# A change to a kernel

A Trainium2 kernel in Tile for eight cores. Each change is traced through the code before it is run; then its result is given, and at the end why.

## The inputs

From the reference program:

~~~python
kernel_name = 'mk_adj_preln_d4_adj_r2_604ab9'
~~~

The reference program's inputs, by name, type and shape, before any split over the cores:

~~~text
x: bfloat16 [4096, 128]
adj: bfloat16 [4096, 4096]
L0_gnn_W: bfloat16 [128, 128]
L0_gnn_b: bfloat16 [128]
L0_gnn_gamma: bfloat16 [128]
L0_gnn_beta: bfloat16 [128]
L1_gnn_W: bfloat16 [128, 128]
L1_gnn_b: bfloat16 [128]
L2_gnn_W: bfloat16 [128, 128]
L2_gnn_B: bfloat16 [128]
L2_gnn_mu: bfloat16 [1]
L2_gnn_sigma: bfloat16 [1]
L3_gnn_weight: bfloat16 [128, 128]
L3_gnn_bias: bfloat16 [128]
~~~

## The kernel

This version passes the check below.

~~~python
import math
from contextlib import ExitStack
import concourse.bass as bass
from concourse import mybir
BF = mybir.dt.bfloat16
F32 = mybir.dt.float32
ACT = mybir.ActivationFunctionType
ALU = mybir.AluOpType
AX = mybir.AxisListType
def input_shard_spec():
    a = ("core_a", "core_b", "hbm")
    return {"x": (a, None), "adj": (a, None)}
def kernel(tc, ins, outs):
    nc = tc.nc
    adj, out = ins["adj"], outs[0]
    G = [list(range(8))]
    with ExitStack() as es:
        pool = es.enter_context(tc.sbuf_pool(name="sb", bufs=1))
        st = es.enter_context(tc.sbuf_pool(name="st", bufs=3))
        ps = es.enter_context(tc.psum_pool(name="ps", bufs=2))
        def T(shape, dt, name, tag=None):
            return pool.tile(shape, dt, name=name, tag=tag or name)
        xn = T([128, 4, 128], BF, "xn")
        nc.sync.dma_start(out=xn[:], in_=ins["x"][:, :].rearrange("(p t) f -> p t f", t=4))
        W = [T([128, 128], BF, n) for n in ["L0_gnn_W", "L1_gnn_W", "L2_gnn_W", "L3_gnn_weight"]]
        nc.scalar.dma_start(out=W[0][:], in_=ins["L0_gnn_W"][:, :])
        b0 = T([128, 128], BF, "b0")
        nc.scalar.dma_start(out=b0[:], in_=bass.AP(ins["L0_gnn_b"], 0, [[0, 128], [1, 128]]))
        nc.scalar.preload_act_table_set("natural_log_exp_and_others")
        raw = [[T([128, 1024], BF, f"raw{t}{c}") for c in range(4)] for t in range(4)]
        adjv = adj[:, :].rearrange("(p t) c -> t p c", t=4)
        for t in range(4):
            for c in range(4):
                nc.sync.dma_start(out=raw[t][c][:], in_=adjv[t][:, c * 1024:(c + 1) * 1024])
        B2 = T([128, 128], BF, "B2")
        musg = T([128, 2], BF, "musg")
        cols = T([128, 3], BF, "cols")
        b3 = T([1, 128], BF, "b3")
        nc.sync.dma_start(out=musg[:, 0:1], in_=bass.AP(ins["L2_gnn_mu"], 0, [[0, 128], [1, 1]]))
        nc.sync.dma_start(out=musg[:, 1:2], in_=bass.AP(ins["L2_gnn_sigma"], 0, [[0, 128], [1, 1]]))
        for k, n in enumerate(["L0_gnn_gamma", "L0_gnn_beta", "L1_gnn_b"]):
            nc.sync.dma_start(out=cols[:, k:k + 1], in_=bass.AP(ins[n], 0, [[1, 128], [1, 1]]))
        for k, n in enumerate(["L1_gnn_W", "L2_gnn_W", "L3_gnn_weight"]):
            nc.sync.dma_start(out=W[k + 1][:], in_=ins[n][:, :])
        nc.sync.dma_start(out=B2[:], in_=bass.AP(ins["L2_gnn_B"], 0, [[0, 128], [1, 128]]))
        nc.sync.dma_start(out=b3[:], in_=bass.AP(ins["L3_gnn_bias"], 0, [[128, 1], [1, 128]]))
        pid = nc.vector.partition_id()
        wz = T([128, 512], BF, "wz")
        nc.vector.memset(wz[:], 0.0)
        ident = T([128, 128], BF, "ident")
        nc.gpsimd.memset(ident[:], 1.0)
        nc.gpsimd.affine_select(out=ident[:], in_=ident[:], pattern=[[-1, 128]], compare_op=ALU.is_equal,
                                fill=0.0, base=0, channel_multiplier=1)
        odiv = T([128, 1], BF, "odiv")
        nc.gpsimd.memset(odiv[:], 1.0 / 128)
        mhalf = T([128, 4], F32, "mhalf")
        nc.gpsimd.memset(mhalf[:], -0.5)
        tiny = T([128, 1], F32, "tiny")
        nc.gpsimd.memset(tiny[:], 1e-12)
        ones = T([128, 128], BF, "ones")
        nc.gpsimd.memset(ones[:], 1.0)
        cen = T([128, 128], BF, "cen")
        nc.vector.tensor_scalar(cen[:], ident[:], -1.0 / 128, None, ALU.add)
        nid = T([128, 128], BF, "nid")
        nc.vector.tensor_scalar(nid[:], ident[:], -1.0, 1.0, ALU.mult, ALU.add)
        bid = T([128, 128], BF, "bid")
        nc.vector.tensor_scalar(bid[:], ident[:], 1e30, None, ALU.mult)
        at = [T([128, 32, 128], BF, f"at{b}") for b in range(4)]
        S = [T([128, 32, 128], BF, f"S{b}") for b in range(4)]
        bnst = T([128, 4, 6], F32, "bnst")
        bnall = T([128, 8, 24], F32, "bnall")
        ev0 = [e[:, h] for e in [T([128, 2, 8, 128], BF, f"ev0{h}", tag=f"evo{h}") for h in range(2)] for h in range(2)]
        def bcst(cc, s, dst, src):
            inc = cc.remote_dma_broadcast_einops(dst, src, remote_sem=s, repeat="R p f -> S p R f")
            cc.wait_inc(s, inc, acquire=[dst])
        def blk(b):
            return slice(b * 128, (b + 1) * 128)
        class Plan:
            now, act, aq, late = 0.0, 0.0, [], []
        P = Plan()
        P.aq, P.late = [], []
        def later(t, fn):
            P.late.append((t, len(P.late), fn))
        def flush(t):
            while True:
                due = [e for e in P.late if e[0] <= t]
                if due:
                    e = min(due)
                    P.late[P.late.index(e)] = (1e9, e[1], None)
                    e[2]()
                    continue
                if P.aq and max(P.act, P.aq[0][0]()) <= t:
                    ready, cost, fn = P.aq.pop(0)
                    P.act = max(P.act, ready()) + cost
                    fn(P.act)
                    continue
                break
        def until(ok):
            t = P.now
            while not ok():
                t += 0.1
                flush(t)
        def step(dt):
            P.now += dt
            flush(P.now)
        xT = T([128, 512], BF, "xT")
        res = [xT]
        def ln_blk(b, Wl, emit, tag="m", onact=False, cent=None):
            lnp = ps.tile([128, 512], F32, name="lnp", tag=tag, bufs=1 if tag[0] == "a" else 2)
            xs = st.tile([128, 128], BF, name="xs")
            sq = st.tile([128, 128], BF, name="sq")
            hh = st.tile([128, 128], BF, name="hh")
            rst = st.tile([128, 1], F32, name="rst")
            rr = list(res)
            cc_ = lnp[:, 0:128]
            def p0():
                if cent is not None:
                    del rr[:2]
                for k, r in enumerate(rr):
                    nc.tensor.matmul(lnp[:, 0:128], lhsT=cen[:], rhs=r[:, blk(b)], start=k == 0, stop=k == len(rr) - 1)
            def p1():
                if onact:
                    nc.scalar.activation(sq[:], cc_, ACT.Square)
                    nc.scalar.activation(hh[:], cc_, ACT.Relu)
                    return
                if cent is None:
                    nc.vector.tensor_copy(xs[:], cc_)
                else:
                    nc.vector.tensor_tensor(xs[:], cc_, cent[:, blk(b)], ALU.add)
                nc.vector.tensor_tensor(sq[:], xs[:], xs[:], ALU.mult)
                nc.vector.tensor_scalar(hh[:], xs[:], 0.0, None, ALU.max)
            def p2():
                nc.tensor.matmul(lnp[:, 256:257], lhsT=sq[:], rhs=odiv[:], start=True, stop=True)
                nc.tensor.matmul(lnp[:, 128:256], lhsT=hh[:], rhs=Wl[:], start=True, stop=True)
            def p3():
                nc.vector.tensor_scalar(rst[:], lnp[:, 256:257], 1e-5, None, ALU.add)
                nc.gpsimd.tensor_tensor(rst[:], rst[:], mhalf[:, 0:1], ALU.pow)
            def p4():
                emit(lnp[:, 128:256], rst)
            return p0, p1, p2, p3, p4
        es.enter_context(tc.manual_schedule(engines={mybir.EngineType.PE, mybir.EngineType.DVE,
                                                     mybir.EngineType.Activation, mybir.EngineType.Pool}))
        colf = T([128, 3], F32, "colf")
        hb1 = T([128, 1], F32, "hb1")
        msf = T([128, 2], F32, "msf")
        gc = T([128, 4], F32, "gc")
        gd = T([128, 3], F32, "gd")
        def consts():
            g = nc.gpsimd
            nc.vector.reciprocal(msf[:], musg[:])
            g.tensor_copy(colf[:], cols[:])
            g.tensor_scalar(hb1[:], colf[:, 2:3], 0.5, None, ALU.mult)
            g.tensor_scalar(gd[:, 0:1], msf[:, 1:2], 0.5 ** 0.5, None, ALU.mult)
            g.tensor_scalar(gc[:, 1:2], msf[:, 0:1], 2.0, None, ALU.mult)
            g.tensor_scalar(gc[:, 2:3], gd[:, 0:1], -1.0, gd[:, 0:1], ALU.mult, ALU.mult)
            g.tensor_scalar(gc[:, 3:4], gc[:, 2:3], msf[:, 0:1], msf[:, 0:1], ALU.mult, ALU.mult)
            g.tensor_scalar(gd[:, 2:3], gc[:, 3:4], math.log(2 / math.pi ** 0.5), None, ALU.add)
            g.tensor_scalar(gd[:, 1:2], gd[:, 0:1], -1.0, msf[:, 0:1], ALU.mult, ALU.mult)
        PB = [0, 2, 3, 1]
        u = [T([128, 4096], F32, f"u{b}") for b in range(4)]
        flat = [[m[b][:].rearrange("p a b -> p (a b)") for b in range(4)] for m in (at, S)]
        def bmask(b, h):
            sl = slice(h * 2048, h * 2048 + 2048)
            nc.vector.tensor_scalar(flat[1][b][:, sl], flat[0][b][:, sl], 0.5, 1e30, ALU.is_ge, ALU.mult)
            if h == 0:
                return
            d = flat[1][b][:, bass.ds(pid * 512 + b * 128, 128)]
            nc.vector.tensor_tensor(d, d, bid[:], ALU.add)
        def mhalf_(b, h):
            sl = slice(h * 2048, h * 2048 + 2048)
            nc.vector.tensor_scalar(flat[1][b][:, sl], flat[0][b][:, sl], 0.5, None, ALU.is_lt)
        def mask(b, done=False):
            if not done:
                nc.vector.tensor_scalar(flat[1][b][:], flat[0][b][:], 0.5, None, ALU.is_lt)
            d = flat[1][b][:, bass.ds(pid * 512 + b * 128, 128)]
            nc.vector.tensor_tensor(d, d, nid[:], ALU.mult)
        def pre(h, n=1, eng=nc.gpsimd):
            sl = slice(h * 256, (h + n) * 256)
            s_ = flat[1][PB[3]][:, sl]
            eng.tensor_tensor(s_, s_, flat[0][PB[3]][:, sl], ALU.mult)
        def lnop(k, n=2):
            nc.scalar.activation(chunk(u, k, n), chunk(flat[1 if k >= 12 else 0], k, n), ACT.Ln, bias=tiny[:])
        CH = 1024
        nmul = [0] * 16
        def chunk(m, k, n=1):
            b, c = PB[k // 4], k % 4
            return m[b][:, c * CH:(c + n) * CH]
        def ebuf(k, n=1):
            b, c = PB[k // 4], k % 4
            v = u[b][:].bitcast(BF).rearrange("p (c h x) -> p c h x", c=4, h=2)
            return v[:, c:c + n, 0, :]
        seen = set()
        def uop(k, n=2):
            seen.update(("u", k + i) for i in range(n))
            x = chunk(u, k, n)
            nc.scalar.activation(x, x, ACT.Exp, scale=-1.0)
        def qop(k):
            assert ("u", k) in seen
            seen.add(("q", k))
            x = chunk(u, k)
            nc.vector.scalar_tensor_tensor(x, x, gc[:, 1:2], x, ALU.subtract, ALU.mult)
        def eop(k, n=2, gauss=False):
            assert all(("u" if gauss else "q", k + i) in seen for i in range(n)), k
            seen.update(("e", k + i) for i in range(n))
            x = chunk(u, k, n).rearrange("p (c x) -> p c x", c=n)
            y = ebuf(k, n)
            if k < 4 or k >= 12:
                y = chunk(flat[1], k, n).rearrange("p (c x) -> p c x", c=n)
                for i in range(n):
                    nmul[k + i] = 2
            if gauss:
                nc.scalar.activation(y, x, ACT.Derivative_Erf, scale=gd[:, 0:1], bias=gd[:, 1:2])
            else:
                nc.scalar.activation(y, x, ACT.Exp, scale=gc[:, 2:3], bias=gd[:, 2:3])
        def mul(k):
            assert ("e", k) in seen, k
            s_ = chunk(flat[1], k)
            nc.vector.tensor_tensor(s_, s_, ebuf(k)[:, 0, :], ALU.mult)
            nmul[k] = 2
        def badd(k, h):
            assert ("q", k) in seen, k
            sl = slice(h * 512, h * 512 + 512)
            x = chunk(u, k)[:, sl]
            nc.gpsimd.tensor_tensor(x, x, chunk(flat[1], k)[:, sl], ALU.add)
        def pmul(k, h, eng=nc.gpsimd):
            assert ("e", k) in seen, k
            s_ = chunk(flat[1], k)[:, h * 512:(h + 1) * 512]
            eng.tensor_tensor(s_, s_, ebuf(k)[:, 0, h * 512:(h + 1) * 512], ALU.mult)
            nmul[k] += 1
        dn = T([128, 4], F32, "dn")
        d3 = T([128, 4], F32, "d3")
        d3m = T([128, 4], F32, "d3m")
        s0n = T([128, 4, 128], F32, "s0n")
        mine0 = [T([128, 128], BF, f"mine0{b}") for b in range(4)]
        dbc = T([128, 512], F32, "dbc")
        y0 = T([128, 512], F32, "y0")
        with tc.collective(replica_groups=G, shared_outs=ev0 + [bnall[:]], sems=5) as cc:
            def warm(n, tag="acc3"):
                wp = ps.tile([128, 512], F32, name="wp", tag=tag, bufs=1 if tag[0] == "a" else 2)
                for _ in range(n):
                    nc.tensor.matmul(wp[:], lhsT=wz[:, 0:128], rhs=wz[:], start=True, stop=True)
            warm(6)
            xps = ps.tile([128, 512], BF, name="xps", tag="m")
            for t in range(4):
                nc.tensor.transpose(xps[:, blk(t)], xn[:, t, :], ident[:])
            nc.vector.tensor_copy(xT[:], xps[:])
            warm(2)
            lx = ps.tile([128, 512], F32, name="lnp", tag="m")
            nc.tensor.matmul(lx[:], lhsT=cen[:], rhs=xT[:], start=True, stop=True)
            sq0 = T([128, 512], BF, "sq0", tag="r1")
            hh0 = T([128, 512], BF, "hh0", tag="r2")
            rst0 = T([128, 4], F32, "rst0")
            nc.scalar.activation(sq0[:], lx[:], ACT.Square)
            nc.scalar.activation(hh0[:], lx[:], ACT.Relu)
            def tchunk(b, c):
                n = b * 4 + c
                tp = ps.tile([128, 8, 128], BF, name="tp", tag="m" if n >= 5 and n % 3 == 2 else "tp")
                for k in range(8):
                    rr, q = k // 4, k % 4
                    nc.tensor.transpose(tp[:, k, :], raw[b][c][:, rr * 512 + q:(rr + 1) * 512:4], ident[:])
                nc.vector.tensor_copy(at[b][:, c * 8:(c + 1) * 8, :], tp[:])
            def rchunk(b, c):
                for k in range(c * 8, c * 8 + 8):
                    nc.tensor.matmul(rsps[:, b:b + 1], lhsT=at[b][:, k, :], rhs=ones[:, 0:1], start=k == 0, stop=k == 31)
            def rsum(b):
                nc.vector.tensor_scalar(dn[:, b:b + 1], rsps[:, b:b + 1], 1e-6, None, ALU.add)
                nc.gpsimd.tensor_tensor(dn[:, b:b + 1], dn[:, b:b + 1], mhalf[:, 0:1], ALU.pow)
            def rsend(b):
                nc.vector.tensor_scalar(mine0[b][:], s0n[:, b, :], dn[:, b:b + 1], None, ALU.mult)
                bcst(cc, cc.sems[b], ev0[b], mine0[b][:])
            def rdiag(b):
                nc.gpsimd.tensor_scalar(dg[:, blk(b)], ident[:], dn[:, b:b + 1], None, ALU.mult)
                nc.gpsimd.tensor_copy(dhi[:, blk(b)], dg[:, blk(b)])
                nc.gpsimd.tensor_tensor(dlo[:, blk(b)], dg[:, blk(b)], dhi[:, blk(b)], ALU.subtract)
            def rdbc(b):
                nc.tensor.matmul(dps[:, blk(b)], lhsT=ones[:], rhs=dhi[:, blk(b)], start=True, stop=False)
                nc.tensor.matmul(dps[:, blk(b)], lhsT=ones[:], rhs=dlo[:, blk(b)], start=False, stop=True)
            def rd3():
                nc.vector.tensor_scalar(d3[:], rsps[:, 0:4], 1.0, 1e-30, ALU.add, ALU.max)
                nc.vector.tensor_scalar(d3m[:], rsps[:, 0:4], 1.0, 0.0, ALU.add, ALU.is_gt)
            acc = {}
            def unit0(q, b):
                if q == 0:
                    acc[b] = ps.tile([128, 128], F32, name=f"acc{b}", bufs=1)
                for r in range(8):
                    nc.tensor.matmul(acc[b][:], lhsT=ev0[q][:, r, :], rhs=at[b][:, r * 4 + q, :],
                                     start=q == 0 and r == 0, stop=q == 3 and r == 7)
            tchunk(0, 0)
            lnop(0, 1)
            warm(1)
            pv0 = ps.tile([128, 512], F32, name="lnp", tag="m")
            for b in range(4):
                nc.tensor.matmul(pv0[:, b:b + 1], lhsT=sq0[:, blk(b)], rhs=odiv[:], start=True, stop=True)
            nc.vector.tensor_scalar(rst0[:], pv0[:, 0:4], 1e-5, None, ALU.add)
            nc.gpsimd.tensor_tensor(rst0[:], rst0[:], mhalf[:], ALU.pow)
            pw0 = ps.tile([128, 512], F32, name="lnp", tag="m")
            for b in range(4):
                nc.tensor.matmul(pw0[:, blk(b)], lhsT=hh0[:, blk(b)], rhs=W[0][:], start=True, stop=True)
            rsps = ps.tile([128, 512], F32, name="lnp", tag="m")
            dps = ps.tile([128, 512], F32, name="dps", tag="acc3", bufs=1)
            dg = T([128, 512], F32, "dg", tag="rn")
            dhi = T([128, 512], BF, "dhi")
            dlo = T([128, 512], BF, "dlo")
            sops = {12: [lambda: lnop(4)], 13: [lambda: lnop(6), lambda: uop(4), lambda: uop(6)],
                    17: [lambda: lnop(8), lambda: lnop(10), lambda: uop(8), lambda: uop(10)]}
            units = {15: [(0, 0)], 17: [(0, 1), (0, 2), (1, 0), (1, 1)]}
            for k in range(1, 18):
                b, c = divmod(k, 4)
                if k < 16:
                    tchunk(b, c)
                if k == 1:
                    for j in range(4):
                        nc.scalar.activation(s0n[:, j, :], pw0[:, blk(j)], ACT.Copy, scale=rst0[:, j:j + 1])
                        nc.gpsimd.tensor_tensor(s0n[:, j, :], s0n[:, j, :], b0[:], ALU.add)
                    lnop(1, 1)
                if k == 3:
                    lnop(2)
                    uop(0)
                    uop(2)
                b2, c2 = divmod(k - 2, 4)
                if k >= 2:
                    rchunk(b2, c2)
                    if c2 == 3:
                        rsum(b2)
                    if c2 == 0 and b2 > 0:
                        rsend(b2 - 1)
                    if c2 == 1 and 0 < b2 < 3:
                        rdiag(b2 - 1)
                    if c2 == 3 and 0 < b2 < 3:
                        rdbc(b2 - 1)
                for e in units.get(k, []):
                    unit0(*e)
                for fn in sops.get(k, []):
                    fn()
            bmask(PB[0], 0)
            rsend(3)
            mask(PB[3])
            rdiag(2)
            rdiag(3)
            bmask(PB[0], 1)
            consts()
            for h in range(5):
                pre(h)
            for e in [(1, 2), (2, 0), (2, 1)]:
                unit0(*e)
            rdbc(2)
            unit0(2, 2)
            nc.vector.tensor_copy(dbc[:, 0:384], dps[:, 0:384])
            rd3()
            pre(8, 8, nc.vector)
            dps = ps.tile([128, 512], F32, name="lnp", tag="m")
            rdbc(3)
            nc.vector.tensor_copy(dbc[:, 384:512], dps[:, 384:512])
            mask(2)
            for q in range(3):
                unit0(q, 3)
            for b in range(4):
                unit0(3, b)
            for b in range(4):
                nc.vector.tensor_tensor(y0[:, blk(b)], acc[b][:], dbc[:, blk(b)], ALU.mult)
                if b > 0:
                    nc.vector.bn_stats(bnst[:, b - 1, :], y0[:, blk(b - 1)])
            nc.vector.bn_stats(bnst[:, 3, :], y0[:, blk(3)])
            bcst(cc, cc.sems[4], bnall[:], bnst[:].rearrange("p a b -> p (a b)"))
            pre(5)
            pre(6)
            mhalf_(3, 0)
        ACTS = [(-0.8, "u", 12, 1), (5.35, "u", 13, 1), (6.4, "u", 14, 1), (6.45, "u", 15, 1), (8.6, "e", 0, 2), (8.65, "e", 2, 2),
                (13.9, "e", 4, 1), (15.0, "e", 5, 1), (15.1, "e", 6, 1), (17.1, "g", 7, 1),
                (18.61, "g", 8, 2), (18.615, "g", 10, 2), (18.63, "g", 12, 2), (18.64, "g", 14, 2)]
        for t, o, k, n in ACTS:
            later(t, {"u": lambda k=k, n=n: uop(k, n), "e": lambda k=k, n=n: eop(k, n),
                      "g": lambda k=k, n=n: eop(k, n, True)}[o])
        later(17.05, lambda: nc.scalar.preload_act_table_set("erf_derivative"))
        for k, t in enumerate([-0.1, 0.0, 1.2, 2.4, 6.5, 9.8, 11.0]):
            later(t, lambda k=k: qop(k))
        for k in range(4):
            for h in range(2):
                later([0.1, 0.2, 1.3, 2.5][k], lambda k=k, h=h: badd(k, h))
        for k, t in zip((4, 5, 7, 8, 9, 10), [15.6, 18.26, 19.5, 20.0, 20.05, 21.7]):
            later(t, lambda k=k: mul(k))
        for h in range(2):
            later([18.27, 19.52][h], lambda h=h: pmul(6, h, (nc.gpsimd, nc.vector)[h]))
        later(21.75, lambda: pmul(11, 0))
        later(21.8, lambda: pmul(11, 1, nc.vector))
        later(4.0, lambda: nc.gpsimd.tensor_tensor(d3[:], d3[:], mhalf[:], ALU.pow))
        later(9.5, lambda: mhalf_(3, 1))
        later(10.2, lambda: mask(3, True))
        later(10.3, lambda: nc.vector.tensor_tensor(d3[:], d3[:], d3m[:], ALU.mult))
        ev = [[T([128, 8, 128], BF, f"ev{l}{q}", tag=f"raw{l}{q}") for q in range(4)] for l in range(4)]
        ev4 = [T([128, 8, 2, 128], BF, f"ev4{h}", tag=f"evo{h}") for h in range(2)]
        mine = [[T([128, 128], BF, f"mine{l}{b}") for b in range(4)] for l in range(5)]
        with tc.collective(replica_groups=G, shared_outs=[e[:] for l in ev for e in l] + [e[:] for e in ev4], sems=20) as cc:
            sent = set()
            def send(l, b):
                sent.add((l, b))
                bcst(cc, cc.sems[l * 4 + b], ev[l][b][:], mine[l][b][:])
            ORDER = [(0, 0), (0, 1), (1, 0), (1, 1), (2, 0), (2, 1), (0, 2), (1, 2),
                     (3, 0), (3, 1), (2, 2), (3, 2), (0, 3), (1, 3), (2, 3), (3, 3)]
            UNIT = 0.53
            def agg(l, M, done):
                acc = [ps.tile([128, 128], F32, name=f"acc{b}", bufs=1) for b in range(4)]
                for q, b in ORDER:
                    until(lambda: (l, q) in sent )
                    for r in range(8):
                        nc.tensor.matmul(acc[b][:], lhsT=ev[l][q][:, r, :], rhs=M[b][:, r * 4 + q, :],
                                         start=q == 0 and r == 0, stop=q == 3 and r == 7)
                    step(UNIT)
                    if q == 3:
                        done(b, acc[b])
            r0 = T([128, 512], BF, "r0")
            r1 = T([128, 512], BF, "r1")
            c4 = ps.tile([128, 512], F32, name="c4", tag="m")
            c4s = T([128, 512], F32, "c4s")
            pr = ps.tile([128, 512], F32, name="pr", tag="m")
            rn = T([128, 4, 128], F32, "rn")
            nc.tensor.matmul(c4[:], lhsT=cen[:], rhs=xT[:], start=True, stop=False)
            nc.tensor.matmul(pr[:], lhsT=ones[0:1, :], rhs=b3[:].rearrange("o (a f) -> o a f", a=1).to_broadcast([1, 4, 128]), start=True, stop=False)
            def e_res(r, bs):
                for b in bs:
                    nc.tensor.matmul(pr[:, blk(b)], lhsT=r[:, blk(b)], rhs=ident[:], start=False, stop=r is r1 and b == 3)
            e_res(xT, range(4))
            warm(9)
            later(17.0, lambda: (e_res(r1, range(3)), warm(2, "acc1")))
            later(18.5, lambda: e_res(r1, [3]))
            later(21.85, lambda: nc.vector.tensor_copy(rn[:].rearrange("p a b -> p (a b)"), pr[:]))
            mv = T([128, 2], F32, "mv")
            nc.vector.bn_aggr(mv[:], bnall[:].rearrange("p a b -> p (a b)"))
            ab = T([128, 2], F32, "ab")
            nc.vector.tensor_scalar(ab[:, 0:1], mv[:, 1:2], 1e-5, None, ALU.add)
            nc.gpsimd.tensor_tensor(ab[:, 0:1], ab[:, 0:1], mhalf[:, 0:1], ALU.pow)
            pre(7)
            nc.vector.tensor_tensor(ab[:, 0:1], ab[:, 0:1], colf[:, 0:1], ALU.mult)
            nm = T([128, 1], F32, "nm")
            nc.vector.tensor_scalar(nm[:], mv[:, 0:1], -1.0, None, ALU.mult)
            nc.vector.scalar_tensor_tensor(ab[:, 1:2], nm[:], ab[:, 0:1], colf[:, 1:2], ALU.mult, ALU.add)
            res.append(r0)
            def scaled(l, b):
                def emit(pw, rst):
                    nc.vector.tensor_scalar(mine[l][b][:], pw, rst[:], None, ALU.mult)
                    send(l, b)
                return emit
            def relu_bn(b):
                if b % 2 == 0:
                    nc.scalar.activation(r0[:, blk(b)], y0[:, blk(b)], ACT.Relu, bias=ab[:, 1:2], scale=ab[:, 0:1])
                    return
                t0 = st.tile([128, 128], F32, name="t0")
                nc.vector.tensor_scalar(t0[:], y0[:, blk(b)], ab[:, 0:1], ab[:, 1:2], ALU.mult, ALU.add)
                nc.vector.tensor_scalar(r0[:, blk(b)], t0[:], 0.0, None, ALU.max)
            parts = [ln_blk(b, W[1], scaled(0, b), f"acc{b}" if b < 2 else "tp", True) for b in range(4)]
            relu_bn(0)
            relu_bn(1)
            parts[0][0]()
            parts[1][0]()
            parts[0][1]()
            relu_bn(2)
            relu_bn(3)
            warm(1)
            parts[0][2]()
            parts[0][3]()
            parts[1][1]()
            parts[2][0]()
            parts[1][2]()
            parts[1][3]()
            parts[3][0]()
            warm(1)
            parts[2][1]()
            parts[0][4]()
            parts[2][2]()
            parts[2][3]()
            warm(1)
            parts[3][1]()
            parts[1][4]()
            parts[3][2]()
            parts[3][3]()
            parts[2][4]()
            parts[3][4]()
            nc.tensor.matmul(c4[:], lhsT=cen[:], rhs=r0[:], start=False, stop=True)
            e_res(r0, range(4))
            warm(1)
            lnop(12)
            lnop(14)
            later(10.0, lambda: nc.vector.tensor_copy(c4s[:], c4[:]))
            nc.scalar.preload_act_table_set("exp_and_others")
            P.now = 0.0
            flush(P.now)
            def at_time(t):
                P.now = max(P.now, t)
                flush(P.now)
            def silu(dst, a):
                th = st.tile([128, 128], F32, name="th")
                nc.scalar.activation(th[:], a[:], ACT.Tanh, bias=hb1[:], scale=0.5)
                zb = st.tile([128, 128], F32, name="zb")
                nc.vector.tensor_scalar(zb[:], a[:], colf[:, 2:3], 0.5, ALU.add, ALU.mult)
                nc.vector.scalar_tensor_tensor(dst, th[:], 1.0, zb[:], ALU.add, ALU.mult)
            x1 = T([128, 512], BF, "x1")
            def l1a(b, a):
                silu(x1[:, blk(b)], a)
                def rest():
                    pw = ps.tile([128, 128], F32, name="pw", tag="tp")
                    nc.tensor.matmul(pw[:], lhsT=x1[:, blk(b)], rhs=W[1][:], start=True, stop=True)
                    nc.vector.tensor_copy(mine[1][b][:], pw[:])
                    send(1, b)
                later(P.now + (1.0 if b == 1 else 1.2), rest)
            agg(0, at, l1a)
            res.append(r1)
            def chain(b, Wl, emit, t, tag="m", d=(0.0, 0.2, 0.7, 0.8, 1.6), onact=False, cent=None):
                for p, dt in zip(ln_blk(b, Wl, emit, tag, onact, cent), d):
                    later(t + dt, p)
            def l1b(b, a):
                silu(r1[:, blk(b)], a)
                def emit(pw, rst):
                    nc.vector.scalar_tensor_tensor(mine[2][b][:], pw, rst[:], B2[:], ALU.mult, ALU.add)
                    send(2, b)
                t, d = [(0.75, (0.0, 0.02, 1.0, 1.05, 1.95)), (0.62, (0.0, 0.02, 1.1, 1.15, 1.7)),
                        (1.16, (0.0, 0.02, 0.9, 0.91, 1.1)), (0.3, (0.0, 0.02, 0.94, 0.95, 2.14))][b]
                chain(b, W[2], emit, P.now + t, "m" if b == 1 else "tp", d)
            agg(1, at, l1b)
            r2 = T([128, 512], BF, "r2")
            res.append(r2)
            def l2(b, a):
                nc.vector.tensor_scalar(r2[:, blk(b)], a[:], math.pi ** 0.5 / 2, None, ALU.mult)
                def emit(pw, rst):
                    nc.vector.tensor_scalar(mine[3][b][:], pw, rst[:], d3[:, b:b + 1], ALU.mult, ALU.mult)
                    send(3, b)
                chain(b, W[3], emit, P.now + 0.5, "tp", cent=c4s, d=(0.0, 0.2, 1.05, 1.1, 2.0))
            acc = [ps.tile([128, 128], F32, name=f"acc{b}", bufs=1) for b in range(4)]
            rdone = set()
            def resid(b):
                rdone.add(b)
                pr2 = ps.tile([128, 128], F32, name="pr2", tag="m")
                nc.tensor.matmul(pr2[:], lhsT=r2[:, blk(b)], rhs=ident[:], start=True, stop=True)
                nc.vector.tensor_tensor(rn[:, b, :], pr2[:], rn[:, b, :], ALU.add)
            outv = out[:, :].rearrange("(r p h b) f -> h p r (b f)", r=8, h=2, b=2, p=128)
            po = {}
            def l2unit(js, b, first, last):
                until(lambda: all((2, q) in sent for q in {j % 4 for j in js}) and all(nmul[4 * PB.index(b) + c] == 2 for c in {j // 8 for j in js}))
                for n, j in enumerate(js):
                    nc.tensor.matmul(acc[b][:], lhsT=ev[2][j % 4][:, j // 4, :], rhs=S[b][:, j, :],
                                     start=first and n == 0, stop=last and n == 7)
                step(UNIT)
                if last:
                    l2(b, acc[b])
                    later(P.now + 2.5, lambda: resid(b))
            def l3unit(q, b):
                until(lambda: (3, q) in sent)
                if q == PB[0]:
                    po[b] = ps.tile([128, 128], F32, name=f"po{b}", tag=f"acc{b}", bufs=1)
                if q == PB[3]:
                    nc.tensor.matmul(po[b][:], lhsT=ident[:], rhs=mine[3][b][:], start=False, stop=False)
                for r in range(8):
                    nc.tensor.matmul(po[b][:], lhsT=at[b][:, r * 4 + q, :], rhs=ev[3][q][:, r, :],
                                     start=q == PB[0] and r == 0, stop=q == PB[3] and r == 7)
                step(UNIT)
                if q == PB[3]:
                    until(lambda: b in rdone)
                    nc.vector.scalar_tensor_tensor(mine[4][b][:], po[b][:], d3[:, b:b + 1], rn[:, b, :], ALU.mult, ALU.add)
                    bcst(cc, cc.sems[16 + b], ev4[b // 2][:, :, b % 2, :], mine[4][b][:])
                    if b % 2:
                        nc.sync.dma_start(out=outv[b // 2], in_=ev4[b // 2][:].rearrange("p r b f -> p r (b f)"))
            def qj(q):
                return [r * 4 + q for r in range(8)]
            at_time(17.9)
            l2unit(qj(0), PB[0], True, False)
            at_time(18.25)
            l2unit(qj(1), PB[0], False, False)
            at_time(18.95)
            warm(3, "m")
            l2unit(qj(2), PB[0], False, False)
            warm(1, "m")
            at_time(20.1)
            l2unit(qj(0), PB[1], True, False)
            l2unit(qj(3), PB[0], False, True)
            for q in range(1, 4):
                l2unit(qj(q), PB[1], False, q == 3)
            for h in range(4):
                l2unit(range(h * 8, h * 8 + 8), PB[2], h == 0, h == 3)
            for h in range(2):
                l2unit(range(h * 8, h * 8 + 8), PB[3], h == 0, h == 3)
            for h in range(2, 4):
                l2unit(range(h * 8, h * 8 + 8), PB[3], h == 0, h == 3)
            for q in PB:
                for b in PB if q != PB[3] else range(4):
                    l3unit(q, b)
            flush(1e7)
~~~

## The check

Each version is built for the chip and then run in the instruction-level simulator with its race detector on. The run must end, and the outputs must be finite and agree with the reference within bounds. A version can fail by a data race, a semaphore race, a deadlock, NaN or inf, wrong values, a read of memory that it has not written, or a refusal by the build. The simulator fills memory that was never written with NaN and refuses most reads of bytes that still belong to an earlier tile. Tile gives a tile its slot at its first write; tiles of one tag take their slots in the order in which the code first writes them, while other ready work may be reordered; a deadlock over slots is found when the kernel is built.

## Change 1, to the kernel above

~~~diff
--- before.py
+++ after.py
@@ -377,9 +377,10 @@
         for k in range(4):
             for h in range(2):
                 later([0.1, 0.2, 1.3, 2.5][k], lambda k=k, h=h: badd(k, h))
-        for k, t in zip((4, 5, 7, 8, 9, 10), [15.6, 18.26, 19.5, 20.0, 20.05, 21.7]):
+        for k, t in zip((5, 7, 8, 9, 10), [18.26, 19.5, 20.0, 20.05, 21.72]):
             later(t, lambda k=k: mul(k))
         for h in range(2):
+            later([16.5, 17.2][h], lambda h=h: pmul(4, h))
             later([18.27, 19.52][h], lambda h=h: pmul(6, h, (nc.gpsimd, nc.vector)[h]))
         later(21.75, lambda: pmul(11, 0))
         later(21.8, lambda: pmul(11, 1, nc.vector))
@@ -423,7 +424,7 @@
             warm(9)
             later(17.0, lambda: (e_res(r1, range(3)), warm(2, "acc1")))
             later(18.5, lambda: e_res(r1, [3]))
-            later(21.85, lambda: nc.vector.tensor_copy(rn[:].rearrange("p a b -> p (a b)"), pr[:]))
+            later(23.3, lambda: nc.vector.tensor_copy(rn[:].rearrange("p a b -> p (a b)"), pr[:]))
             mv = T([128, 2], F32, "mv")
             nc.vector.bn_aggr(mv[:], bnall[:].rearrange("p a b -> p (a b)"))
             ab = T([128, 2], F32, "ab")
@@ -512,8 +513,8 @@
                 def emit(pw, rst):
                     nc.vector.scalar_tensor_tensor(mine[2][b][:], pw, rst[:], B2[:], ALU.mult, ALU.add)
                     send(2, b)
-                t, d = [(0.75, (0.0, 0.02, 1.0, 1.05, 1.95)), (0.62, (0.0, 0.02, 1.1, 1.15, 1.7)),
-                        (1.16, (0.0, 0.02, 0.9, 0.91, 1.1)), (0.3, (0.0, 0.02, 0.94, 0.95, 2.14))][b]
+                t, d = [(0.75, (0.0, 0.02, 1.0, 1.05, 2.1)), (0.62, (0.0, 0.02, 1.1, 1.15, 1.9)),
+                        (1.13, (0.0, 0.02, 0.93, 0.94, 1.13)), (0.3, (0.0, 0.02, 0.94, 0.95, 2.14))][b]
                 chain(b, W[2], emit, P.now + t, "m" if b == 1 else "tp", d)
             agg(1, at, l1b)
             r2 = T([128, 512], BF, "r2")
@@ -523,7 +524,7 @@
                 def emit(pw, rst):
                     nc.vector.tensor_scalar(mine[3][b][:], pw, rst[:], d3[:, b:b + 1], ALU.mult, ALU.mult)
                     send(3, b)
-                chain(b, W[3], emit, P.now + 0.5, "tp", cent=c4s, d=(0.0, 0.2, 1.05, 1.1, 2.0))
+                chain(b, W[3], emit, P.now + 0.3, "tp", cent=c4s, d=(0.0, 0.02, 1.05, 1.1, 1.9))
             acc = [ps.tile([128, 128], F32, name=f"acc{b}", bufs=1) for b in range(4)]
             rdone = set()
             def resid(b):
@@ -541,7 +542,7 @@
                 step(UNIT)
                 if last:
                     l2(b, acc[b])
-                    later(P.now + 2.5, lambda: resid(b))
+                    later(P.now + 3.2, lambda: resid(b))
             def l3unit(q, b):
                 until(lambda: (3, q) in sent)
                 if q == PB[0]:
@@ -569,8 +570,8 @@
             l2unit(qj(2), PB[0], False, False)
             warm(1, "m")
             at_time(20.1)
+            l2unit(qj(3), PB[0], False, True)
             l2unit(qj(0), PB[1], True, False)
-            l2unit(qj(3), PB[0], False, True)
             for q in range(1, 4):
                 l2unit(qj(q), PB[1], False, q == 3)
             for h in range(4):
~~~

### Trace

1. Hunks in diff order.
 - `mul(4)` on DVE at 15.6 becomes `pmul(4, h)` on Pool at 16.5 and 17.2, touching chunk 4 of `S[2]`, `u[2]` and `nmul[4]`. `mul(10)` moves from 21.7 to 21.72.
 - The copy of `pr` (PSUM tag `m`) into `rn` moves from 21.85 to 23.3.
 - The `l1b` chain offsets for blocks 0, 1 and 2 change (tags `tp` and `m`, tiles `xs`, `sq`, `hh`, `rst`, send semaphores 8 to 10).
 - The `l2` chain starts at +0.3, with offsets 0.02 and 1.9 (tag `tp`, `c4s`, semaphores 12 to 15).
 - `resid` moves from +2.5 to +3.2 (tag `m`, `rn`).
 - `l2unit(qj(3), PB[0])` now precedes `l2unit(qj(0), PB[1])`.

2. The emission clock. In `ORDER` the first entry of a pair is q, so `done` fires after trips 9, 10, 12 and 16. With `UNIT = 0.53`, agg 0 finishes blocks at 4.77, 5.30, 6.36 and 8.48, and agg 1 at 13.25, 13.78, 14.84 and 16.96. `flush` takes `min(due)`, so emission follows the listed times. `until` flushes ahead but does not change `P.now`.

3. Is `pmul(4, h)` legal, and does it count correctly? The assertion `("e", k) in seen` needs `eop(4)`, listed at 13.9, before 16.5. Chunk 4 lies outside `k < 4 or k >= 12`, so `eop` wrote `ebuf(4)` in `u[2]` and left `nmul[4]` at 0. Two calls take it 0→1→2. The halves are columns 0:512 and 512:1024, covering all 1024. Both operands are SBUF bf16, and the Trainium skill's PSUM page bars Pool only from PSUM. Each half is written once, after `mask(2)` wrote `S[2]`, and these are ordinary tile accesses for which Tile makes the waits.

4. Does any reader of chunk 4 come before 17.2? Of the PE units, only those with `b == PB[1] == 2` read `S[2]`, from 20.63 onward. Their `until` requires `nmul` of chunks 4 to 7 to equal 2: chunk 4 at 17.2, 5 at 18.26, 6 at 19.52, 7 at 19.5. All are emitted by 20.1, so the PE instructions are traced after the multiplies. Pool neighbours are b2's `p3` pow at 16.91 and `pmul(6, 0)` at 18.27. The former needs b2's `p2` on PE at 16.90, which depends on nothing from `pmul(4, 1)`.

5. `mul(10)` at 21.72: `eop(10, 2)` is listed at 18.615, and its reader, the third PB[2] unit, starts at 23.81. This closes.

6. New `l1b` times:
 - b0 (`tp`): 14.00, 14.02, 15.00, 15.05, 16.10.
 - b1 (`m`): 14.40, 14.42, 15.50, 15.55, 16.30.
 - b2 (`tp`): 15.97, 15.99, 16.90, 16.91, 17.10.
 - b3 (`tp`): 17.26, 17.28, 18.20, 18.21, 19.40.

 b2's `p0` now precedes b0's last read. Could PE wait for b0's slot while b2's `p1` on DVE sits ahead of b0's `p4`? Tag `tp` has 2 slots. The last `pw` user was read at 9.68, so b2 takes the second slot while b0 holds the first. b3 at 17.26 comes after both `p4`. No cycle.

7. The `st` pools have 3 slots. `rst` is live for b0 from 15.05 to 16.10, b1 from 15.55 to 16.30 and b2 from 16.91 to 17.10: at most two at once. `sq` and `hh` live from `p1` to `p2`, b0 and b1 overlapping, with b2 starting after 15.50. The sends keep the order 0, 1, 2, 3, each on its own semaphore.

8. Do the sends precede the units that read them? The qj(0) unit starts at 17.9 (sent 16.10), qj(1) at 18.43 (16.30), qj(2) at 18.96 (17.10), and qj(3) at 20.1 (19.40). PE already carries b3's `p2`, flushed by the step to 18.43, ahead of the qj(3) matmuls that wait for the remote data. No core's send therefore sits behind its own wait.

9. Swapped units. `acc[0]` gets start at qj(0) and stop on the last matmul of qj(3), as before. `acc[2]` lives under another bufs=1 tag in another bank, so neither group's start clears the other's written bits; per the PSUM page of the Trainium skill, start clears one bank. The `last` of block 0 now falls at `P.now = 20.63`. PB[1] ends at 22.75, PB[2] at 24.87, PB[3] at 26.99.

10. `l2` chains:
 - b0: 20.93, 20.95, 21.98, 22.03, 22.83.
 - b2: 23.05, 23.07, 24.10, 24.15, 24.95.
 - b3: 25.17 to 27.07.
 - b1: 27.29 to 29.19.

 No two overlap on `tp`. `p1` at +0.02 still follows `p0`. `cent` is `c4s`, copied at 10.0; `d3` is finished at 10.3; r2's block is written by `l2` itself before the chain.

11. Is `rn` written before `resid` reads it? Block 0's `resid` is at 20.63 + 3.2 = 23.83, the copy at 23.3. The step to 23.81 emits the copy, the next step emits `resid`. Sorted flushing keeps that order under any `until`. Others are 25.95, 28.07 and 30.19. `pr` is complete after `e_res(r1, [3])` at 18.5, before the copy.

12. Does holding `pr` until 23.3 starve tag `m`? Two slots: `c4` frees at 10.0, b1's chain uses that slot from 14.40 to 16.30, and the two warm tiles at 18.96 and 19.49 reuse it in turn, with only PE involved. The next `m` tile is `pr2`, first written at 23.83, behind the copy. No wait points forward.

13. Layer 3 starts at 26.99. It needs (3,0) at 22.83, (3,2) at 24.95, (3,3) at 27.07 and (3,1) at 29.19. The units for q=3 begin at 31.23 and for q=1 at 33.35, after all four. `until(lambda: b in rdone)` covers `rn`, the last at 30.19.

14. Weighing: the arithmetic is unchanged apart from a split into halves, and every moved read still follows its writer. The riskiest new access is the `rn` copy close to the first `resid`, closed by 23.3 < 23.83 under `e = min(due)`. Second is b2's early `p0`, closed by the free `tp` slot. The forecast is a pass.

Verdict before the run: it passes the check (chance of passing: 90 in 100).

### Result

The version passed the check.

## Why change 1 passed

A near version read memory that it had not written, or went out of bounds:

~~~text
concourse.bass_interp.WorkerFailure: Worker process crashed during simulation: 1 (exit code 1), 2 (exit code 1), 3 (exit code 1), 4 (exit code 1), 5 (exit code 1), 6 (exit code 1), 7 (exit code 1), 8 (exit code 1)
Worker 1 raised RuntimeError: Attempt to read data for sbuf tensor rn_825 (id: 120) accessed memory that's potentially conflicting with
- dg_267 (line 22, id: 76)
(The other workers' errors are in this exception's `raised`, and on stderr.)
~~~

From that version to this one:

~~~diff
--- before.py
+++ after.py
@@ -425,5 +425,5 @@
             later(17.0, lambda: (e_res(r1, range(3)), warm(2, "acc1")))
             later(18.5, lambda: e_res(r1, [3]))
-            later(23.9, lambda: nc.vector.tensor_copy(rn[:].rearrange("p a b -> p (a b)"), pr[:]))
+            later(23.3, lambda: nc.vector.tensor_copy(rn[:].rearrange("p a b -> p (a b)"), pr[:]))
             mv = T([128, 2], F32, "mv")
             nc.vector.bn_aggr(mv[:], bnall[:].rearrange("p a b -> p (a b)"))
~~~

The place that could most easily break is the first read of `rn`. `rn` carries `tag="rn"`, the tag of `dg`, and its only filling write is the copy of `pr`. The reader is `resid`, with `nc.vector.tensor_tensor(rn[:, b, :], pr2[:], rn[:, b, :], ALU.add)`.

The swap puts `l2unit(qj(3), PB[0], False, True)` first after `at_time(20.1)`, so it ends at 20.63, and `later(P.now + 3.2, ...)` lists `resid(0)` at 23.83. The copy is listed at 23.3. `flush` emits due entries by `e = min(due)`, so the copy is traced first, in the step to 23.81, and the read follows its writer.

The near version differs only in listing the copy at 23.9. Both entries then fall due in the step to 24.34 and `min(due)` emits `resid` at 23.83 first. It reads `rn` while the bytes are still those of `dg`. The message names exactly that pair, `rn_825` and `dg_267`.

The rule is that most reads of a tile must be traced after the writes that fill the bytes they read, here the copy into `rn`; it comes from the code and the message. Before the change the copy stood at 21.85 and `resid(0)` at 21.16 + 2.5 = 23.66.

On a chip. No chip run of this version is shown, and a pass in the simulator leaves that open.

The trace in hindsight. The forecast was right. Step 11 decided it: 23.3 comes before 23.83, and `min(due)` keeps that order. It did not mention that `rn` shares its tag with `dg`, which is what the near version's message shows.

Step 4 is false in "Pool neighbours are b2's `p3` pow at 16.91 and `pmul(6, 0)` at 18.27". After `pmul(4, 1)` at 17.2 the next Pool instruction is b3's `p3` pow at 18.21, and `pmul(6, 0)` follows it. The pow waits on b3's `p2` at 18.20, which needs nothing from `pmul(4, 1)`, so the conclusion stands.

The pass settles the doubts of steps 6 and 12 over slots of `tp` and `m`.

To carry over. When a change moves both a deferred write and its deferred reader, or reorders the units that set the reader's time, recompute both emission times and confirm that the write is emitted first, above all where the tile takes over another tile's tag.
